# Four residual layers: attention or linear recurrence, then routed or gated feed-forward

A Trainium2 kernel in Tile, and a series of changes to it. Each change is traced through the code, then its result is given.

The kernel keeps all rows of x in SBUF as blocks of 512 rows, more than two of them, and carries them through four layers, each a token mixer followed by a feed-forward part. `pre_norm` normalizes a pair of blocks on VectorE, with the square root on ScalarE, and transposes them on TensorE through the "tr" bank, and ScalarE copies the result into `xT`. Attention makes a first pass of scores for row maxima, writes `q0` less these maxima into `qa`, then makes a second, key-by-query pass whose exponentials feed the value matmuls. Every PSUM tile is one bank, shared by tag: "mm" 2, "po" 1, "tr" 1, "s" 3 and "av" 1. Dependencies between tile accesses order the engines, and a tile keeps its slot from its first write until its last reader is done.

## The inputs

The reference program's inputs, by name, type and shape:

~~~text
L0_attn_x: float32 [16, 256, 128]
L0_attn_W_qkv: float32 [384, 128]
L0_attn_b_qkv: float32 [384]
L0_ffn_Wr: float32 [128, 8]
L0_ffn_W1: float32 [8, 128, 512]
L0_ffn_W2: float32 [8, 512, 128]
L1_attn_log_lambda_raw: float32 [128]
L1_attn_Wb: float32 [128, 128]
L1_attn_bb: float32 [128]
L1_attn_Wc: float32 [128, 128]
L1_attn_bc: float32 [128]
L1_attn_gamma: float32 [128]
L1_attn_beta: float32 [128]
L1_ffn_router_W: float32 [128, 15]
L1_ffn_router_b: float32 [15]
L1_ffn_sW1: float32 [128, 128]
L1_ffn_sb1: float32 [128]
L1_ffn_sW2: float32 [128, 128]
L1_ffn_sb2: float32 [128]
L1_ffn_eW1: float32 [15, 128, 128]
L1_ffn_eb1: float32 [15, 128]
L1_ffn_eW2: float32 [15, 128, 128]
L1_ffn_eb2: float32 [15, 128]
L2_attn_Wq: float32 [128, 128]
L2_attn_Wk: float32 [128, 128]
L2_attn_Wv: float32 [128, 128]
L2_ffn_Wr: float32 [128, 8]
L2_ffn_br: float32 [8]
L2_ffn_W1: float32 [8, 128, 512]
L2_ffn_b1: float32 [8, 512]
L2_ffn_W2: float32 [8, 512, 128]
L2_ffn_b2: float32 [8, 128]
L3_attn_W_attn: float32 [128, 384]
L3_attn_b_attn: float32 [384]
L3_attn_W_proj: float32 [128, 128]
L3_attn_b_proj: float32 [128]
L3_ffn_w_gate: int32 [384, 128]
L3_ffn_w_up: int32 [384, 128]
L3_ffn_w_down: int32 [128, 384]
~~~

## The kernel

This version passes the check below.

~~~python
import math
from contextlib import ExitStack
import numpy as np
import concourse.bass as bass
import concourse.bacc as bacc
import concourse.tile as tile
from concourse import mybir
from concourse.bass_utils import run_bass_kernel_spmd
from concourse.masks import make_identity
from concourse._compat import with_exitstack
F32 = mybir.dt.float32
I32 = mybir.dt.int32
AF = mybir.ActivationFunctionType
ALU = mybir.AluOpType
AX = mybir.AxisListType
PSUM = bass.MemoryType.PSUM
P = 128
T = 256
H = 16
D = 8
BT = 4
BLK = BT * P
E0, FF = 8, 512
E1 = 15
HID = 384
EPS = 1e-5
NEG = -1e30
ROWS = ("b_v0", "b_c", "gamma", "beta", "b_v3", "b_proj", "b_router", "b_r2")
def row_a(m):
    return 8 * ((m + 1) % 4)
def tables(nb):
    f = np.float32
    p = np.arange(P)
    strip, inner = p // 32, p % 32
    own = np.stack([(inner // 8) == m for m in range(4)], 1).astype(f)
    first = np.stack([inner == row_a(m) for m in range(4)], 1).astype(f)
    second = np.stack([inner == row_a(m) + 1 for m in range(4)], 1).astype(f)
    scale = f(1.0 / math.sqrt(D))
    t = {}
    freqs = (f(1.0) / f(10000.0) ** (np.arange(0, D, 2, dtype=f) / f(D))).astype(f)
    ang = np.arange(T, dtype=f)[:, None] * freqs[None, :]
    pair = (p % D) // 2
    t["cos"] = np.cos(ang).astype(f)[:, pair].T
    t["sin"] = np.sin(ang).astype(f)[:, pair].T * np.where(p % 2 == 0, f(-1), f(1))[:, None]
    ang2 = np.arange(nb, dtype=f)[:, None] * freqs[None, :]
    which, sign = (p % D) % (D // 2), np.where(p % D < D // 2, f(1), f(-1))
    turn = (np.cos(ang2).astype(f)[:, which] + np.sin(ang2).astype(f)[:, which] * sign).T
    t["qmask"] = own * scale
    t["kmask"] = own
    t["qmask2"] = (turn[:, :, None] * own[:, None, :] * scale).reshape(P, nb * 4)
    t["kmask2"] = (turn[:, :, None] * own[:, None, :]).reshape(P, nb * 4)
    t["krow"] = first
    t["zero"] = np.zeros((P, 1), f)
    slope = np.stack([0.5 ** (4 * strip + m + 1) for m in range(4)], 1).astype(f)
    t["qrow3"] = second * slope
    pos = np.arange(T, dtype=f)
    t["krow3"] = (first[:, :, None] + second[:, :, None] * pos).reshape(P, 4 * T)
    tri = np.where(p[None, :] <= p[:, None], f(0), f(NEG))
    t["mask3"] = np.concatenate([tri, np.zeros((P, P), f), tri], 1)
    t["upper"] = (p[:, None] < p[None, :]).astype(f)
    t["pick8"] = np.broadcast_to(np.arange(E0, 0, -1, dtype=f), (P, E0))
    t["pick15"] = np.broadcast_to(np.arange(E1, 0, -1, dtype=f), (P, E1))
    at, n = {}, 0
    for k, v in t.items():
        at[k] = (n, n + v.shape[1])
        n += v.shape[1]
    return np.ascontiguousarray(np.concatenate(list(t.values()), 1), dtype=f), at
@with_exitstack
def four_layers(ctx: ExitStack, tc: tile.TileContext, a: dict, out: bass.AP, at: dict):
    nc = tc.nc
    V, S, G, PE = nc.vector, nc.scalar, nc.gpsimd, nc.tensor
    N = a["x"].shape[0]
    NT = N // P
    NBLK = N // BLK
    CAP = max(math.ceil(N * 2 * 1.25 / E0), 1)
    const = ctx.enter_context(tc.tile_pool(name="const", bufs=1))
    wts = ctx.enter_context(tc.tile_pool(name="wts", bufs=1))
    work = ctx.enter_context(tc.tile_pool(name="work", bufs=2))
    small = ctx.enter_context(tc.tile_pool(name="small", bufs=3))
    ps = ctx.enter_context(tc.tile_pool(name="ps", bufs=1, space=PSUM))
    def bank(tag, bufs, name):
        return ps.tile([P, BLK], F32, tag=tag, bufs=bufs, name=name)
    def mm_bank(name):
        return bank("mm", 2, name)
    def po_bank(name):
        return bank("po", 1, name)
    def tr_bank(name):
        return bank("tr", 1, name)
    xb = [const.tile([P, BT, P], F32, tag=f"x{i}", name=f"x{i}") for i in range(NBLK)]
    def load_x(i):
        nc.sync.dma_start(
            xb[i], a["x"][i * BLK : (i + 1) * BLK, :].rearrange("(t p) d -> p t d", p=P)
        )
    def load(name, shape=None, src=None, dtype=F32, tag=None):
        src = a[name] if src is None else src
        t = wts.tile(list(shape or src.shape), dtype, tag=tag or name, name=name)
        nc.sync.dma_start(t, src)
        return t
    for i in range(NBLK):
        load_x(i)
    tab = load("tables")
    def c(name):
        return tab[:, at[name][0] : at[name][1]]
    cols = load("cols")
    rows_w = a["rows"].shape[1]
    rows = load("rows", (P, rows_w), a["rows"].partition_broadcast(P))
    row = {}
    n = 0
    for name in ROWS:
        w = {"b_router": E1, "b_r2": E0}.get(name, P)
        row[name] = rows[:, n : n + w]
        n += w
    def load_moe(l):
        w1 = load(f"W1_{l}", (P, E0, FF), a[f"W1_{l}"].rearrange("e d f -> d e f"), tag="moe1")
        w2 = load(
            f"W2_{l}", (P, E0, FF // P, P), a[f"W2_{l}"].rearrange("e (c p) d -> p e c d", p=P), tag="moe2"
        )
        return w1, w2
    wr0 = load("Wr_0")
    wa0 = load("attn_0")
    moe = {0: load_moe(0)}
    wbc = load("bc_1")
    wr1 = load("router_1")
    sw = load("shared_1")
    ew1 = load("eW1", (P, E1, P), a["eW1"].rearrange("e d h -> d e h"))
    ew2 = load("eW2", (P, E1, P), a["eW2"].rearrange("e h d -> h e d"))
    eb1 = load("eb1")
    eb2 = load("eb2")
    wa2 = load("attn_2")
    wr2 = load("Wr_2")
    b1_2 = load("b1_2")
    b2_2 = load("b2_2")
    wa3 = load("attn_3")
    wproj = load("proj_3")
    ident = const.tile([P, P], F32, tag="ident", name="ident")
    make_identity(nc, ident)
    ones = const.tile([P, P], F32, tag="ones", name="ones")
    V.memset(ones, 1.0)
    eps = const.tile([P, 1], F32, tag="eps", name="eps")
    V.memset(eps, EPS)
    vaug = []
    for i in range(2):
        t = const.tile([P, BT, H, 32], F32, tag=f"vaug{i}", name=f"vaug{i}")
        G.memset(t, 0.0)
        G.memset(t[:, :, :, D : D + 1], 1.0)
        vaug.append(t)
    maxs = const.tile([P, 2, 4, P], F32, tag="maxs", name="maxs")
    G.memset(maxs, 0.0)
    def normalize(srcs, dst_of, name):
        n = len(srcs) * BT
        mv = small.tile([P, n, 2], F32, tag="mv", name=f"mv_{name}")
        for i, src in enumerate(srcs):
            st = small.tile([P, BT, 6], F32, tag="bnst", name=f"bnst_{name}_{i}")
            for t in range(BT):
                V.bn_stats(st[:, t, :], src[:, t, :])
                V.bn_aggr(mv[:, i * BT + t, :], st[:, t, :])
        sd = small.tile([P, n], F32, tag="sd", name=f"sd_{name}")
        S.activation(sd, mv[:, :, 1], AF.Sqrt, bias=eps)
        rs = small.tile([P, n], F32, tag="rstd", name=f"rstd_{name}")
        V.reciprocal(rs, sd)
        for i, src in enumerate(srcs):
            dst = dst_of(i)
            for t in range(BT):
                k = i * BT + t
                V.tensor_scalar(
                    dst[:, t, :], src[:, t, :], mv[:, k, 0:1], rs[:, k : k + 1], ALU.subtract, ALU.mult
                )
    xn, xT = {}, {}
    def pre_norm(l, blks):
        for i in blks:
            xn[i] = work.tile([P, BT, P], F32, tag="xn", bufs=4, name=f"xn{l}_{i}")
        normalize([xb[i] for i in blks], lambda k: xn[blks[k]], f"{l}_{blks[0]}")
        for i in blks:
            tr = tr_bank(f"trx{l}_{i}")
            for t in range(BT):
                PE.transpose(tr[:, t * P : (t + 1) * P], xn[i][:, t, :], ident)
            xT[i] = work.tile([P, BLK], F32, tag="xT", bufs=8, name=f"xT{l}_{i}")
            S.copy(xT[i], tr)
    def route(l, n, ne, k, logits, bias, pick, gates):
        nm = f"{l}_{n}_{nc.next_id()}"
        def wide(tag):
            return small.tile([P, n, ne], F32, tag=tag, bufs=2 if tag == "cur" else 1, name=f"{tag}_{nm}")
        def thin(tag):
            return small.tile([P, n], F32, tag=tag, bufs=2, name=f"{tag}_{nm}")
        def over(x):
            return x.unsqueeze(2).to_broadcast([P, n, ne])
        def along(x):
            return x.unsqueeze(1).to_broadcast([P, n, ne])
        lg = wide("lg")
        if bias is None:
            V.tensor_copy(lg, logits)
        else:
            V.tensor_tensor(lg, logits, along(bias), ALU.add)
        mx = thin("mx")
        V.tensor_reduce(mx, lg, AX.X, ALU.max)
        V.tensor_tensor(lg, lg, over(mx), ALU.subtract)
        S.activation(lg, lg, AF.Exp)
        sm = thin("sm")
        V.tensor_reduce(sm, lg, AX.X, ALU.add)
        rs = thin("rs")
        V.reciprocal(rs, sm)
        pr = wide("pr")
        V.tensor_tensor(pr, lg, over(rs), ALU.mult)
        cur, sel = pr, None
        for i in range(k):
            mx = thin("mx")
            V.tensor_reduce(mx, cur, AX.X, ALU.max)
            key = wide("lg")
            V.tensor_tensor(key, cur, over(mx), ALU.is_equal)
            V.tensor_tensor(key, key, along(pick), ALU.mult)
            mk = thin("mk")
            V.tensor_reduce(mk, key, AX.X, ALU.max)
            hot = wide("hot")
            V.tensor_tensor(hot, key, over(mk), ALU.is_equal)
            if i < k - 1:
                nxt = wide("cur")
                V.scalar_tensor_tensor(nxt, hot, -2.0, cur, ALU.mult, ALU.add)
                cur = nxt
            if sel is None:
                sel = wide("sel")
                V.tensor_copy(sel, hot)
            else:
                V.tensor_tensor(sel, sel, hot, ALU.add)
        V.tensor_tensor(gates, pr, sel, ALU.mult)
    def capacity(g):
        def wide(name):
            return work.tile([P, E0, NT], F32, tag="hT", bufs=6, name=name)
        def over(x):
            return x.unsqueeze(2).to_broadcast([P, E0, NT])
        def total(x, name):
            part = small.tile([P, E0], F32, tag="cap_part", name=f"part_{name}")
            V.tensor_reduce(part, x, AX.X, ALU.add)
            tot = po_bank(f"tot_{name}")
            PE.matmul(tot[:, :E0], ones, part, start=True, stop=True)
            return tot[:, :E0]
        thr = const.tile([P, E0], I32, tag="cap_thr", name="cap_thr")
        V.memset(thr, 0)
        cmp = wide("cap_cmp")
        for bit in range(29, -1, -1):
            cand = small.tile([P, E0], I32, tag="cap_cand", name=f"cand{bit}")
            V.tensor_scalar(cand, thr, 1 << bit, None, ALU.bitwise_or)
            V.tensor_tensor(cmp, g, over(cand.bitcast(F32)), ALU.is_ge)
            tot = total(cmp, f"b{bit}")
            hit = small.tile([P, E0], I32, tag="cap_hit", name=f"hit{bit}")
            V.tensor_scalar(hit, tot, float(CAP), None, ALU.is_ge)
            V.scalar_tensor_tensor(thr, hit, bit, thr, ALU.logical_shift_left, ALU.bitwise_or)
        tf = over(thr.bitcast(F32))
        above = wide("cap_above")
        V.tensor_tensor(above, g, tf, ALU.is_gt)
        V.tensor_tensor(cmp, g, tf, ALU.is_equal)
        room = const.tile([P, E0], F32, tag="cap_room", name="cap_room")
        V.tensor_scalar(room, total(above, "above"), -1.0, float(CAP), ALU.mult, ALU.add)
        flat = cmp.rearrange("p e t -> p (e t)")
        sums = po_bank("cap_sums")
        PE.matmul(sums[:, : E0 * NT], ones, flat, start=True, stop=True)
        keep = wide("cap_keep")
        V.memset(keep, 1.0)
        V.memset(keep[:, :, 0:1], 0.0)
        run = wide("cap_run")
        runf = run.rearrange("p e t -> p (e t)")
        V.tensor_tensor_scan(
            runf, keep.rearrange("p e t -> p (e t)"), sums[:, : E0 * NT], 0.0, ALU.mult, ALU.add
        )
        V.tensor_tensor(runf, runf, sums[:, : E0 * NT], ALU.subtract)
        own = po_bank("cap_own")
        PE.matmul(own[:, : E0 * NT], c("upper"), flat, start=True, stop=True)
        V.tensor_tensor(runf, runf, own[:, : E0 * NT], ALU.add)
        V.tensor_tensor(run, run, over(room), ALU.is_lt)
        V.tensor_tensor(run, run, cmp, ALU.mult)
        V.tensor_tensor(run, run, above, ALU.add)
        V.tensor_tensor(g, g, run, ALU.mult)
    def project(w, i, name):
        pq = mm_bank(name)
        PE.matmul(pq, w, xT[i], start=True, stop=True)
        return pq
    def qk_block(l, i):
        got = []
        for s in range(2):
            f = work.tile([P, BLK], F32, tag=f"qk{s}", name=f"qk{s}_{l}_{i}")
            if l == 0:
                u = work.tile([P, BLK], F32, tag="rope", bufs=1, name=f"rope{s}_{i}")
                for k, (dst, ang) in enumerate(((f, "cos"), (u, "sin"))):
                    pq = project(wa0[:, (2 * s + k) * P : (2 * s + k + 1) * P], i, f"pqk{s}{k}_{i}")
                    V.scalar_tensor_tensor(
                        dst.rearrange("p (b t) -> p b t", t=T),
                        pq.rearrange("p (b t) -> p b t", t=T),
                        cols[:, 2 * s + k : 2 * s + k + 1],
                        c(ang).unsqueeze(1).to_broadcast([P, BLK // T, T]),
                        ALU.add,
                        ALU.mult,
                    )
                G.tensor_tensor(f, f, u, ALU.add)
            else:
                w = wa2 if l == 2 else wa3
                pq = project(w[:, s * P : (s + 1) * P], i, f"pqk{s}_{l}_{i}")
                if l == 2:
                    S.copy(f, pq)
                else:
                    S.activation(f, pq, AF.Identity, bias=cols[:, 4 + s : 5 + s])
            got.append(f)
        return got
    def values(l, i):
        w = {0: wa0[:, 4 * P : 5 * P], 2: wa2[:, 2 * P : 3 * P], 3: wa3[:, 2 * P : 3 * P]}[l]
        pv = mm_bank(f"pv{l}_{i}")
        for t in range(BT):
            PE.matmul(pv[:, t * P : (t + 1) * P], xT[i][:, t * P : (t + 1) * P], w, start=True, stop=True)
        va = vaug[i % 2]
        src = pv.rearrange("p (t h d) -> p t h d", t=BT, h=H)
        dst = va[:, :, :, 0:D]
        if l == 2:
            V.tensor_copy(dst, src)
        else:
            b = row[f"b_v{l}"].rearrange("p (h d) -> p h d", d=D)
            V.tensor_tensor(dst, src, b.unsqueeze(1).to_broadcast([P, BT, H, D]), ALU.add)
        return va
    def attention(l, i):
        qf, kf = qk_block(l, i)
        va = values(l, i)
        causal = l == 3
        if causal:
            G.tensor_tensor(
                xb[i], xb[i], row["b_proj"].unsqueeze(1).to_broadcast([P, BT, P]), ALU.add
            )
        for bb in range(BLK // T):
            b = i * (BLK // T) + bb
            nm = f"{l}_{b}"
            tk = slice(bb * T, (bb + 1) * T)
            q0 = work.tile([P, 4, T], F32, tag="q0", name=f"q0_{nm}")
            ka = work.tile([P, 4, T], F32, tag="ka", name=f"ka_{nm}")
            qm = c("qmask2")[:, b * 4 : b * 4 + 4] if l == 2 else c("qmask")
            km = c("kmask2")[:, b * 4 : b * 4 + 4] if l == 2 else c("kmask")
            for m in range(4):
                qrow = c("qrow3")[:, m : m + 1] if causal else c("zero")
                G.tensor_scalar(q0[:, m, :], qf[:, tk], qm[:, m : m + 1], qrow, ALU.mult, ALU.add)
                if causal:
                    V.scalar_tensor_tensor(
                        ka[:, m, :], kf[:, tk], km[:, m : m + 1],
                        c("krow3")[:, m * T : (m + 1) * T], ALU.mult, ALU.add,
                    )
                else:
                    G.tensor_scalar(
                        ka[:, m, :], kf[:, tk], km[:, m : m + 1], c("krow")[:, m : m + 1], ALU.mult, ALU.add
                    )
            mx = maxs
            qa = work.tile([P, 4, T], F32, tag="qa", bufs=1, name=f"qa_{nm}")
            for m in range(4):
                for j in range(4):
                    st = slice(32 * j, 32 * j + 32)
                    at_col = 32 * j + row_a(m)
                    s1 = bank("s", 3, f"s1_{nm}_{m}{j}")
                    if not causal:
                        for q in range(2):
                            PE.matmul(
                                s1[:, q * T : (q + 1) * T], q0[st, m, q * P : (q + 1) * P], ka[st, m, :],
                                start=True, stop=True,
                            )
                        V.tensor_reduce(
                            mx[:, :, m, at_col], s1.rearrange("p (q k) -> p q k", q=2), AX.X, ALU.max
                        )
                    else:
                        PE.matmul(s1[:, 0:P], q0[st, m, 0:P], ka[st, m, 0:P], start=True, stop=True)
                        PE.matmul(s1[:, P : P + T], q0[st, m, P:T], ka[st, m, :], start=True, stop=True)
                        for q, (lo, hi) in enumerate(((0, P), (P, P + T))):
                            junk = work.tile([P, T], F32, tag="junk", name=f"junk_{nm}_{m}{j}{q}")
                            V.tensor_tensor_reduce(
                                junk[:, : hi - lo], s1[:, lo:hi], c("mask3")[:, lo:hi], 1.0, -3e38,
                                ALU.add, ALU.max, mx[:, q, m, at_col : at_col + 1],
                            )
                if m % 2:
                    tr = tr_bank(f"trm_{nm}_{m}")
                    for k in range(2):
                        for q in range(2):
                            PE.transpose(
                                tr[:, k * T + q * P : k * T + (q + 1) * P], mx[:, q, m - 1 + k, :], ident
                            )
                    V.tensor_tensor(
                        qa[:, m - 1 : m + 1, :].rearrange("p m t -> p (m t)"),
                        q0[:, m - 1 : m + 1, :].rearrange("p m t -> p (m t)"),
                        tr, ALU.subtract,
                    )
            y = work.tile([P, 2, P], F32, tag="y", name=f"y_{nm}")
            for m in range(4):
                pr = []
                for j in range(4):
                    st = slice(32 * j, 32 * j + 32)
                    s2 = bank("s", 3, f"s2_{nm}_{m}{j}")
                    w = P + T if causal else 2 * T
                    PE.matmul(s2[:, 0:T], ka[st, m, 0:P], qa[st, m, :], start=True, stop=True)
                    PE.matmul(
                        s2[:, T:w], ka[st, m, P:T], qa[st, m, 2 * T - w :], start=True, stop=True
                    )
                    e = work.tile([P, 2 * T], F32, tag="e", bufs=5, name=f"e_{nm}_{m}{j}")
                    S.activation(e[:, :w], s2[:, :w], AF.Exp)
                    if causal:
                        dg = e.rearrange("p (g k) -> p g k", g=2)[:, :, 0:P]
                        G.affine_select(
                            dg, dg, pattern=[[0, 2], [1, P]], compare_op=ALU.is_ge, fill=0.0,
                            base=0, channel_multiplier=-1,
                        )
                    pr.append(e)
                av = bank("av", 1, f"av_{nm}_{m}")
                for k in range(2):
                    for j in range(4):
                        w0 = P if causal and k else 0
                        PE.matmul(
                            av[32 * j : 32 * j + 32, w0:T],
                            va[:, 2 * bb + k, 4 * j + m, :],
                            pr[j][:, k * T : k * T + T - w0],
                            start=k == 0, stop=k == 1,
                        )
                avs = work.tile([P, T], F32, tag="avs", name=f"avs_{nm}_{m}")
                V.tensor_copy(avs, av[:, :T])
                tr = tr_bank(f"tra_{nm}_{m}")
                for q in range(2):
                    PE.transpose(tr[:, q * P : (q + 1) * P], avs[:, q * P : (q + 1) * P], ident)
                t4 = tr[:, :T].rearrange("p (q j d) -> p q j d", q=2, d=32)
                rc = small.tile([P, 2, 4, 1], F32, tag="rc", name=f"rc_{nm}_{m}")
                V.reciprocal(rc, t4[:, :, :, D : D + 1])
                V.tensor_tensor(
                    y.rearrange("p q (j f) -> p q j f", f=32)[:, :, :, 8 * m : 8 * m + 8],
                    t4[:, :, :, 0:D], rc.to_broadcast([P, 2, 4, D]), ALU.mult,
                )
            xs = xb[i][:, 2 * bb : 2 * bb + 2, :]
            if not causal:
                G.tensor_tensor(xs, xs, y, ALU.add)
            else:
                tr = tr_bank(f"try_{nm}")
                for q in range(2):
                    PE.transpose(tr[:, q * P : (q + 1) * P], y[:, q, :], ident)
                yT = work.tile([P, T], F32, tag="yT", name=f"yT_{nm}")
                S.copy(yT, tr[:, :T])
                po = po_bank(f"poy_{nm}")
                for q in range(2):
                    PE.matmul(po[:, q * P : (q + 1) * P], yT[:, q * P : (q + 1) * P], wproj, start=True, stop=True)
                V.tensor_tensor(xs, xs, po[:, :T].rearrange("p (q d) -> p q d", q=2), ALU.add)
    def logits_of(i, w, ne, po, at_tile):
        for t in range(BT):
            k = at_tile + t
            PE.matmul(po[:, k * ne : (k + 1) * ne], xT[i][:, t * P : (t + 1) * P], w, start=True, stop=True)
    def add_gated(i, po, gate):
        for t in range(BT):
            V.scalar_tensor_tensor(
                xb[i][:, t, :], po[:, t * P : (t + 1) * P], gate(t), xb[i][:, t, :], ALU.mult, ALU.add
            )
    def experts(l, i, w1, w2, bias, gate):
        nf = FF // P
        for e in range(E0):
            hs = []
            for f in range(nf):
                hT = work.tile([P, BLK], F32, tag="hT", bufs=6, name=f"hT{l}_{i}_{e}{f}")
                hs.append(hT)
                ph = mm_bank(f"ph{l}_{i}_{e}{f}")
                PE.matmul(ph, w1[:, e, f * P : (f + 1) * P], xT[i], start=True, stop=True)
                if bias is None:
                    S.activation(hT, ph, AF.Relu)
                else:
                    S.activation(hT, ph, AF.Relu, bias=bias[:, e * nf + f : e * nf + f + 1])
            po = po_bank(f"po{l}_{i}_{e}")
            for t in range(BT):
                for f in range(nf):
                    PE.matmul(
                        po[:, t * P : (t + 1) * P], hs[f][:, t * P : (t + 1) * P], w2[:, e, f, :],
                        start=f == 0, stop=f == nf - 1,
                    )
            add_gated(i, po, lambda t: gate(e, t))
    def gates_T(l, i, g, ne):
        tr = tr_bank(f"trg{l}_{i}")
        for t in range(BT):
            PE.transpose(tr[:ne, t * P : (t + 1) * P], g[:, t, :], ident)
        gT = work.tile([ne, BLK], F32, tag="gT", bufs=1, name=f"gT{l}_{i}")
        V.tensor_copy(gT, tr[:ne, :])
        return gT
    def add_rows(i, po):
        xf = xb[i].rearrange("p t d -> p (t d)")
        V.tensor_tensor(xf, xf, po, ALU.add)
    g0 = const.tile([P, E0, NT], F32, tag="g0", name="g0")
    lg0 = bank("av", 1, "lg0")
    for i in range(0, NBLK, 2):
        blks = list(range(i, min(i + 2, NBLK)))
        pre_norm(0, blks)
        for k in blks:
            logits_of(k, wr0, E0, lg0, k * BT)
    route(
        0, NT, E0, 2, lg0[:, : NT * E0].rearrange("p (t e) -> p t e", e=E0), None, c("pick8"),
        g0.rearrange("p e t -> p t e"),
    )
    capacity(g0)
    for i in range(NBLK):
        attention(0, i)
        experts(0, i, *moe[0], None, lambda e, t, i=i: g0[:, e, i * BT + t : i * BT + t + 1])
    lam = const.tile([P, 3], F32, tag="lam", name="lam")
    S.activation(lam[:, 0:1], cols[:, 6:7], AF.Exp, scale=-1.0)
    V.tensor_scalar(lam[:, 0:1], lam[:, 0:1], 1.0, None, ALU.add)
    V.reciprocal(lam[:, 0:1], lam[:, 0:1])
    V.tensor_scalar(lam[:, 1:2], lam[:, 0:1], -1.0, 1.0, ALU.mult, ALU.add)
    V.tensor_tensor(lam[:, 2:3], lam[:, 1:2], cols[:, 7:8], ALU.mult)
    decay = const.tile([P, BLK], F32, tag="decay", name="decay")
    V.memset(decay, 1.0)
    V.tensor_scalar(decay, decay, lam[:, 0:1], None, ALU.mult)
    V.memset(decay.rearrange("p (b t) -> p b t", t=T)[:, :, 0:1], 0.0)
    def recurrence(blks):
        zs = {}
        for i in blks:
            pb = mm_bank(f"pb_{i}")
            PE.matmul(pb, wbc[:, 0:P], xT[i], start=True, stop=True)
            v = work.tile([P, BLK], F32, tag="qk0", name=f"v1_{i}")
            S.activation(v, pb, AF.Identity, bias=lam[:, 2:3], scale=lam[:, 1:2])
            h = work.tile([P, BLK], F32, tag="qk1", name=f"h1_{i}")
            V.tensor_tensor_scan(h, decay, v, 0.0, ALU.mult, ALU.add)
            po = po_bank(f"po1_{i}")
            for t in range(BT):
                PE.matmul(
                    po[:, t * P : (t + 1) * P], h[:, t * P : (t + 1) * P], wbc[:, P : 2 * P],
                    start=True, stop=True,
                )
            z = zs[i] = work.tile([P, BT, P], F32, tag="z", bufs=2, name=f"z_{i}")
            V.tensor_tensor(z, xn[i], po.rearrange("p (t d) -> p t d", t=BT), ALU.add)
            G.tensor_tensor(z, z, row["b_c"].unsqueeze(1).to_broadcast([P, BT, P]), ALU.add)
        normalize([zs[i] for i in blks], lambda k: zs[blks[k]], f"z_{blks[0]}")
        for i in blks:
            z = zs[i]
            G.tensor_tensor(z, z, row["gamma"].unsqueeze(1).to_broadcast([P, BT, P]), ALU.mult)
            G.tensor_tensor(z, z, row["beta"].unsqueeze(1).to_broadcast([P, BT, P]), ALU.add)
            G.tensor_tensor(xb[i], xb[i], z, ALU.add)
    def experts_1(i):
        lg = po_bank(f"lg1_{i}")
        logits_of(i, wr1, E1, lg, 0)
        cw = small.tile([P, BT, E1 + 1], F32, tag="cw", name=f"cw_{i}")
        V.memset(cw[:, :, E1 : E1 + 1], 1.0)
        route(
            1, BT, E1, 3, lg[:, : BT * E1].rearrange("p (t e) -> p t e", e=E1), row["b_router"],
            c("pick15"), cw[:, :, 0:E1],
        )
        cT = gates_T(1, i, cw, E1 + 1)
        for e in range(-1, E1):
            w1 = sw[:, 0:P] if e < 0 else ew1[:, e, :]
            w2 = sw[:, P : 2 * P] if e < 0 else ew2[:, e, :]
            b1 = cols[:, 8:9] if e < 0 else eb1[:, e : e + 1]
            ph = mm_bank(f"ph1_{i}_{e}")
            PE.matmul(ph, w1, xT[i], start=True, stop=True)
            hT = work.tile([P, BLK], F32, tag="hT", bufs=6, name=f"h1T_{i}_{e}")
            S.activation(hT, ph, AF.Relu, bias=b1)
            po = po_bank(f"po1_{i}_{e}")
            for t in range(BT):
                s = slice(t * P, (t + 1) * P)
                PE.matmul(po[:, s], hT[:, s], w2, start=True, stop=e >= 0)
                if e < 0:
                    PE.matmul(po[:, s], cT[:, s], eb2, start=False, stop=True)
            if e < 0:
                add_rows(i, po)
            else:
                add_gated(i, po, lambda t: cw[:, t, e : e + 1])
    for i in range(0, NBLK, 2):
        blks = list(range(i, min(i + 2, NBLK)))
        pre_norm(1, blks)
        recurrence(blks)
        for k in blks:
            experts_1(k)
    moe[2] = load_moe(2)
    for i in range(0, NBLK, 2):
        blks = list(range(i, min(i + 2, NBLK)))
        pre_norm(2, blks)
        for k in blks:
            attention(2, k)
            lg = po_bank(f"lg2_{k}")
            logits_of(k, wr2, E0, lg, 0)
            g = small.tile([P, BT, E0], F32, tag="g2", name=f"g2_{k}")
            route(
                2, BT, E0, 1, lg[:, : BT * E0].rearrange("p (t e) -> p t e", e=E0), row["b_r2"],
                c("pick8"), g,
            )
            gT = gates_T(2, k, g, E0)
            po = po_bank(f"pb2_{k}")
            for t in range(BT):
                s = slice(t * P, (t + 1) * P)
                PE.matmul(po[:, s], gT[:, s], b2_2, start=True, stop=True)
            add_rows(k, po)
            experts(2, k, *moe[2], b1_2, lambda e, t, g=g: g[:, t, e : e + 1])
    w3i = load("ffn_3", dtype=I32, tag="eW1")
    w3 = wts.tile([P, 3, HID], F32, tag="eW2", name="w3")
    V.tensor_scalar(w3, w3i.rearrange("p (s h) -> p s h", s=3), float(np.float32(1.0 / 127.0)), None, ALU.mult)
    nh = HID // P
    def gated(i):
        hs = []
        for f in range(nh):
            s = slice(f * P, (f + 1) * P)
            pg = project(w3[:, 0, s], i, f"pg_{i}_{f}")
            g = work.tile([P, BLK], F32, tag="hT", bufs=6, name=f"g3_{i}_{f}")
            S.activation(g, pg, AF.Silu)
            pu = project(w3[:, 1, s], i, f"pu_{i}_{f}")
            h = work.tile([P, BLK], F32, tag="hT", bufs=6, name=f"h3_{i}_{f}")
            V.tensor_tensor(h, pu, g, ALU.mult)
            hs.append(h)
        po = po_bank(f"po3_{i}")
        for t in range(BT):
            s = slice(t * P, (t + 1) * P)
            for f in range(nh):
                PE.matmul(po[:, s], hs[f][:, s], w3[:, 2, f * P : (f + 1) * P], start=f == 0, stop=f == nh - 1)
        add_rows(i, po)
    for i in range(0, NBLK, 2):
        blks = list(range(i, min(i + 2, NBLK)))
        pre_norm(3, blks)
        for k in blks:
            attention(3, k)
            gated(k)
            nc.sync.dma_start(
                out[k * BLK : (k + 1) * BLK, :].rearrange("(t p) d -> p t d", p=P), xb[k]
            )
def layout(i):
    cat, asc = np.concatenate, np.ascontiguousarray
    nb = i["L0_attn_x"].shape[0]
    swap = np.arange(P) ^ 1
    w, b = i["L0_attn_W_qkv"], i["L0_attn_b_qkv"]
    q, k, v = w[:P], w[P : 2 * P], w[2 * P :]
    bq, bk, bv = b[:P], b[P : 2 * P], b[2 * P :]
    b3 = i["L3_attn_b_attn"]
    a = {
        "x": i["L0_attn_x"].reshape(nb * T, P),
        "tables": tables(nb)[0],
        "cols": np.stack(
            [bq, bq[swap], bk, bk[swap], b3[:P], b3[P : 2 * P], i["L1_attn_log_lambda_raw"],
             i["L1_attn_bb"], i["L1_ffn_sb1"]], 1,
        ),
        "rows": cat(
            [bv, i["L1_attn_bc"], i["L1_attn_gamma"], i["L1_attn_beta"], b3[2 * P :], i["L3_attn_b_proj"],
             i["L1_ffn_router_b"], i["L2_ffn_br"]]
        )[None, :],
        "Wr_0": i["L0_ffn_Wr"],
        "attn_0": cat([q, q[swap], k, k[swap], v], 0).T,
        "W1_0": i["L0_ffn_W1"],
        "W2_0": i["L0_ffn_W2"],
        "bc_1": cat([i["L1_attn_Wb"], i["L1_attn_Wc"]], 0).T,
        "router_1": i["L1_ffn_router_W"],
        "shared_1": cat([i["L1_ffn_sW1"], i["L1_ffn_sW2"]], 1),
        "eW1": i["L1_ffn_eW1"],
        "eW2": i["L1_ffn_eW2"],
        "eb1": i["L1_ffn_eb1"].T,
        "eb2": cat([i["L1_ffn_eb2"], i["L1_ffn_sb2"][None, :]], 0),
        "attn_2": cat([i["L2_attn_Wq"], i["L2_attn_Wk"], i["L2_attn_Wv"]], 0).T,
        "Wr_2": i["L2_ffn_Wr"],
        "W1_2": i["L2_ffn_W1"],
        "b1_2": i["L2_ffn_b1"].reshape(E0 * FF // P, P).T,
        "W2_2": i["L2_ffn_W2"],
        "b2_2": i["L2_ffn_b2"],
        "attn_3": i["L3_attn_W_attn"],
        "proj_3": i["L3_attn_W_proj"],
        "ffn_3": cat(
            [i["L3_ffn_w_gate"].T, i["L3_ffn_w_up"].T,
             i["L3_ffn_w_down"].T.reshape(HID // P, P, P).transpose(1, 0, 2).reshape(P, HID)], 1,
        ),
    }
    return {n: asc(x) for n, x in a.items()}
def kernel(**inputs):
    inputs = {n: np.asarray(x) for n, x in inputs.items()}
    shape = inputs["L0_attn_x"].shape
    nc = bacc.Bacc("TRN2", target_bir_lowering=False, num_devices=1)
    arrays, args = {}, {}
    for name, x in layout(inputs).items():
        arrays[f"in_{name}"] = x
        args[name] = nc.dram_tensor(f"in_{name}", x.shape, mybir.dt.from_np(x.dtype), kind="ExternalInput").ap()
    out = nc.dram_tensor("out_0", (shape[0] * T, P), F32, kind="ExternalOutput").ap()
    with tile.TileContext(nc) as tc:
        four_layers(tc, args, out, tables(shape[0])[1])
    r = run_bass_kernel_spmd(nc, [arrays], core_ids=[0])
    return r.results[0]["out_0"].reshape(shape)
~~~

## The check

Each version is built for the chip and then run in the instruction-level simulator with its race detector on. The run must end, and the outputs must be finite and agree with the reference within bounds. A version can fail by a data race (a PSUM bank conflict among them), a semaphore race, a deadlock, NaN or inf, wrong values, a read of memory that it has not written, or a refusal by the build. The simulator fills memory that was never written with NaN and refuses most reads of bytes that still belong to an earlier tile. Tile gives a tile its slot at its first write; tiles of one tag take their slots in the order in which the code first writes them, while other ready work may be reordered; a deadlock over slots is found when the kernel is built.

## Change 1, to the kernel above

~~~diff
--- before.py
+++ after.py
@@ -398,7 +398,7 @@
                             base=0, channel_multiplier=-1,
                         )
                     pr.append(e)
-                av = bank("av", 1, f"av_{nm}_{m}")
+                av = tr_bank(f"av_{nm}_{m}")
                 for k in range(2):
                     for j in range(4):
                         w0 = P if causal and k else 0
~~~

The change takes the attention accumulator av from the single bank tagged "tr" instead of the one tagged "av". Two things are to be checked: whether avs has copied av out before the tra transposes need the same slot, and whether the matmuls that fill av depend on no later "tr" tile.

`V.tensor_copy(avs, av[:, :T])` is the only reader of `av`. The next "tr" tile in code order is the `tra` tile, and its transposes read `avs`, so its first write needs the finished copy. The copy needs only the eight value matmuls and one of the two `avs` slots, which the transposes of earlier `tra` tiles free. The slot passes from `av` to `tra`, and `tra` gives it up after the reciprocal and the multiply into `y`.

Those matmuls read `va`, which comes from an "mm" tile, and `pr[j]`, which comes from `s2`, `ka` and `qa`. `qa` needs the two `trm` tiles, written earlier at m = 1 and m = 3 and freed by the subtraction. The order on the single slot is trm, trm, then av and tra four times, with try last in layer 3. None waits for a later one.

Old contents of the bank do not matter. Each strip j writes its own 32-partition quadrant, `start=k == 0` overwrites columns 0 to T there, and k = 1 accumulates; the copy reads only those columns. The tags still sum to 2 + 1 + 1 + 3 + 1 = 8 banks, with "av" kept by `lg0`.

Verdict: it passes the check.

Result: the version passed the check.

## Change 2, to the kernel above

~~~diff
--- before.py
+++ after.py
@@ -57,6 +57,7 @@
     t["krow3"] = (first[:, :, None] + second[:, :, None] * pos).reshape(P, 4 * T)
     tri = np.where(p[None, :] <= p[:, None], f(0), f(NEG))
     t["mask3"] = np.concatenate([tri, np.zeros((P, P), f), tri], 1)
+    t["mask3t"] = tri.T
     t["upper"] = (p[:, None] < p[None, :]).astype(f)
     t["pick8"] = np.broadcast_to(np.arange(E0, 0, -1, dtype=f), (P, E0))
     t["pick15"] = np.broadcast_to(np.arange(E1, 0, -1, dtype=f), (P, E1))
@@ -344,28 +345,29 @@
             mx = maxs
             qa = work.tile([P, 4, T], F32, tag="qa", bufs=1, name=f"qa_{nm}")
             for m in range(4):
+                s1 = [bank("s", 4, f"s1_{nm}_{m}{j}") for j in range(4)]
+                for q in range(2):
+                    for j in range(4):
+                        st = slice(32 * j, 32 * j + 32)
+                        lo = q * P if causal else q * T
+                        w = P if causal and q == 0 else T
+                        PE.matmul(
+                            s1[j][:, lo : lo + w], q0[st, m, q * P : (q + 1) * P], ka[st, m, 0:w],
+                            start=True, stop=True,
+                        )
                 for j in range(4):
-                    st = slice(32 * j, 32 * j + 32)
                     at_col = 32 * j + row_a(m)
-                    s1 = bank("s", 3, f"s1_{nm}_{m}{j}")
                     if not causal:
-                        for q in range(2):
-                            PE.matmul(
-                                s1[:, q * T : (q + 1) * T], q0[st, m, q * P : (q + 1) * P], ka[st, m, :],
-                                start=True, stop=True,
-                            )
                         V.tensor_reduce(
-                            mx[:, :, m, at_col], s1.rearrange("p (q k) -> p q k", q=2), AX.X, ALU.max
+                            mx[:, :, m, at_col], s1[j].rearrange("p (q k) -> p q k", q=2), AX.X, ALU.max
                         )
-                    else:
-                        PE.matmul(s1[:, 0:P], q0[st, m, 0:P], ka[st, m, 0:P], start=True, stop=True)
-                        PE.matmul(s1[:, P : P + T], q0[st, m, P:T], ka[st, m, :], start=True, stop=True)
-                        for q, (lo, hi) in enumerate(((0, P), (P, P + T))):
-                            junk = work.tile([P, T], F32, tag="junk", name=f"junk_{nm}_{m}{j}{q}")
-                            V.tensor_tensor_reduce(
-                                junk[:, : hi - lo], s1[:, lo:hi], c("mask3")[:, lo:hi], 1.0, -3e38,
-                                ALU.add, ALU.max, mx[:, q, m, at_col : at_col + 1],
-                            )
+                        continue
+                    for q, (lo, hi) in enumerate(((0, P), (P, P + T))):
+                        junk = work.tile([P, T], F32, tag="junk", name=f"junk_{nm}_{m}{j}{q}")
+                        V.tensor_tensor_reduce(
+                            junk[:, : hi - lo], s1[j][:, lo:hi], c("mask3")[:, lo:hi], 1.0, -3e38,
+                            ALU.add, ALU.max, mx[:, q, m, at_col : at_col + 1],
+                        )
                 if m % 2:
                     tr = tr_bank(f"trm_{nm}_{m}")
                     for k in range(2):
~~~

The change adds a mask3t table and issues the first-pass score matmuls of all four strips into four s1 tiles before any maximum is taken. Two things are to be checked: whether the column ranges written to s1[j] match those the reductions read in both the causal and non-causal cases, and whether four "s" buffers fit in PSUM beside the other tags.

In the non-causal case `lo` is 0 or 256 and `w` is 256, so `s1[j]` is written in columns 0:256 and 256:512, and the reduction reads all 512 as two halves. In the causal case q = 0 writes 0:128 with keys 0:128, and q = 1 writes 128:384 with keys 0:256. The two reductions read 0:128 and 128:384. The ranges match in both cases.

Each tile from `bank` is one PSUM bank. "mm" takes 2, "po" 1, "tr" 1 and "av" 1; four for "s" makes nine against eight banks, so the second place fails.

An earlier obstacle stands in the same tag. In `attention(0, 0)` the list `s1 = [bank("s", 4, f"s1_{nm}_{m}{j}") for j in range(4)]` gives "s" four slots. The second pass is unchanged and asks for `s2 = bank("s", 3, f"s2_{nm}_{m}{j}")`. Tiles of one tag share one set of slots, so 3 cannot stand beside 4, and the build refuses this call while it traces the first attention block. The bank total is taken only when the whole pool is laid out, so it is not reached.

Verdict: the build refuses it.

Result: the version was refused by the build.

~~~text
AssertionError: In a pool, same tags must have the same bufs, align_bytes and offset, but bufs 3 != 4 or align_bytes 32 != 32 or offset None != None for s
  line 665, in kernel: four_layers(tc, args, out, tables(shape[0])[1])
  line 491, in four_layers: attention(0, i)
  line 388, in attention: s2 = bank("s", 3, f"s2_{nm}_{m}{j}")
  line 83, in bank: return ps.tile([P, BLK], F32, tag=tag, bufs=bufs, name=name)
~~~

## Change 3, on top of change 1

~~~diff
--- before.py
+++ after.py
@@ -344,28 +344,29 @@
             mx = maxs
             qa = work.tile([P, 4, T], F32, tag="qa", bufs=1, name=f"qa_{nm}")
             for m in range(4):
+                s1 = [bank("s", 4, f"s1_{nm}_{m}{j}") for j in range(4)]
+                for q in range(2):
+                    for j in range(4):
+                        st = slice(32 * j, 32 * j + 32)
+                        lo = q * P if causal else q * T
+                        w = P if causal and q == 0 else T
+                        PE.matmul(
+                            s1[j][:, lo : lo + w], q0[st, m, q * P : (q + 1) * P], ka[st, m, 0:w],
+                            start=True, stop=True,
+                        )
                 for j in range(4):
-                    st = slice(32 * j, 32 * j + 32)
                     at_col = 32 * j + row_a(m)
-                    s1 = bank("s", 3, f"s1_{nm}_{m}{j}")
                     if not causal:
-                        for q in range(2):
-                            PE.matmul(
-                                s1[:, q * T : (q + 1) * T], q0[st, m, q * P : (q + 1) * P], ka[st, m, :],
-                                start=True, stop=True,
-                            )
                         V.tensor_reduce(
-                            mx[:, :, m, at_col], s1.rearrange("p (q k) -> p q k", q=2), AX.X, ALU.max
+                            mx[:, :, m, at_col], s1[j].rearrange("p (q k) -> p q k", q=2), AX.X, ALU.max
                         )
-                    else:
-                        PE.matmul(s1[:, 0:P], q0[st, m, 0:P], ka[st, m, 0:P], start=True, stop=True)
-                        PE.matmul(s1[:, P : P + T], q0[st, m, P:T], ka[st, m, :], start=True, stop=True)
-                        for q, (lo, hi) in enumerate(((0, P), (P, P + T))):
-                            junk = work.tile([P, T], F32, tag="junk", name=f"junk_{nm}_{m}{j}{q}")
-                            V.tensor_tensor_reduce(
-                                junk[:, : hi - lo], s1[:, lo:hi], c("mask3")[:, lo:hi], 1.0, -3e38,
-                                ALU.add, ALU.max, mx[:, q, m, at_col : at_col + 1],
-                            )
+                        continue
+                    for q, (lo, hi) in enumerate(((0, P), (P, P + T))):
+                        junk = work.tile([P, T], F32, tag="junk", name=f"junk_{nm}_{m}{j}{q}")
+                        V.tensor_tensor_reduce(
+                            junk[:, : hi - lo], s1[j][:, lo:hi], c("mask3")[:, lo:hi], 1.0, -3e38,
+                            ALU.add, ALU.max, mx[:, q, m, at_col : at_col + 1],
+                        )
                 if m % 2:
                     tr = tr_bank(f"trm_{nm}_{m}")
                     for k in range(2):
@@ -381,16 +382,18 @@
             y = work.tile([P, 2, P], F32, tag="y", name=f"y_{nm}")
             for m in range(4):
                 pr = []
+                s2 = [bank("s", 4, f"s2_{nm}_{m}{j}") for j in range(4)]
+                w = P + T if causal else 2 * T
+                for k in range(2):
+                    for j in range(4):
+                        st = slice(32 * j, 32 * j + 32)
+                        PE.matmul(
+                            s2[j][:, k * T : w if k else T], ka[st, m, k * P : (k + 1) * P],
+                            qa[st, m, 2 * T - w if k else 0 :], start=True, stop=True,
+                        )
                 for j in range(4):
-                    st = slice(32 * j, 32 * j + 32)
-                    s2 = bank("s", 3, f"s2_{nm}_{m}{j}")
-                    w = P + T if causal else 2 * T
-                    PE.matmul(s2[:, 0:T], ka[st, m, 0:P], qa[st, m, :], start=True, stop=True)
-                    PE.matmul(
-                        s2[:, T:w], ka[st, m, P:T], qa[st, m, 2 * T - w :], start=True, stop=True
-                    )
                     e = work.tile([P, 2 * T], F32, tag="e", bufs=5, name=f"e_{nm}_{m}{j}")
-                    S.activation(e[:, :w], s2[:, :w], AF.Exp)
+                    S.activation(e[:, :w], s2[j][:, :w], AF.Exp)
                     if causal:
                         dg = e.rearrange("p (g k) -> p g k", g=2)[:, :, 0:P]
                         G.affine_select(
@@ -474,7 +477,7 @@
         xf = xb[i].rearrange("p t d -> p (t d)")
         V.tensor_tensor(xf, xf, po, ALU.add)
     g0 = const.tile([P, E0, NT], F32, tag="g0", name="g0")
-    lg0 = bank("av", 1, "lg0")
+    lg0 = tr_bank("lg0")
     for i in range(0, NBLK, 2):
         blks = list(range(i, min(i + 2, NBLK)))
         pre_norm(0, blks)
~~~

The change groups the s1 and s2 score matmuls over four "s" buffers and moves lg0 into the "tr" bank. Two things are to be checked: whether the key and query slices for s1[j] and s2[j] cover exactly the columns read later, and whether lg0 can hold the only "tr" slot across the block-pair loop while pre_norm transposes later blocks.

For `s1[j]` the non-causal writes are 0:256 and 256:512, and the reduction reads all 512 columns. The causal writes are 0:128 and 128:384, the two ranges that are reduced. For `s2[j]`, k = 0 writes 0:256 with keys 0:128 and all queries. k = 1 writes 256:512, or 256:384 in the causal case, where queries start at 2 * 256 - 384 = 128. The exponential reads `:w`, so 512 or 384 columns. These slices agree, both askers of "s" say 4, and 2 + 1 + 1 + 4 is eight banks.

`tr_bank` has one slot. After blocks 0 and 1 are transposed and copied out, the first logits matmul writes `lg0` and takes that slot. Its only reader is `V.tensor_copy(lg, logits)` in `route`, after the whole block-pair loop.

On the second trip the transposes of block 2 need the "tr" slot. The slot waits for the copy in `route`; the copy waits for block 2's logits; these wait for `xT[2]`; and `xT[2]` is copied from the very trx tile that has no slot. Nothing can break this circle, so the schedule deadlocks.

Verdict: it deadlocks.

Result: the version deadlocked.

~~~text
DeadlockException: Deadlock detected!
Tile cw_3_8136 (needed by I-8137, InstMemset from kernel.py::532) is waiting for a slot of tag 'cw' of pool 'small' (bufs=3); all of that tag's slots are held by cw_0_7208, cw_1_7480, cw_2_7864.
Tile trx0_2_233 (needed by I-234, InstMatmult from kernel.py::176) is waiting for a slot of tag 'tr' of pool 'ps' (bufs=1); all of that tag's slots are held by lg0_144.
Tile xn0_6_310 (needed by I-335, InstTensorScalarPtr from kernel.py::165) is waiting for a slot of tag 'xn' of pool 'work' (bufs=4); all of that tag's slots are held by xn0_2_200, xn0_3_201, xn0_4_255, xn0_5_256.
Tile W1_2_9715 (needed by I-9716, InstDMACopy from kernel.py::97) is waiting for a slot of tag 'moe1' of pool 'wts' (bufs=1); all of that tag's slots are held by W1_0_96.
[cut]
~~~

## Change 4, on top of change 1

~~~diff
--- before.py
+++ after.py
@@ -57,6 +57,7 @@
     t["krow3"] = (first[:, :, None] + second[:, :, None] * pos).reshape(P, 4 * T)
     tri = np.where(p[None, :] <= p[:, None], f(0), f(NEG))
     t["mask3"] = np.concatenate([tri, np.zeros((P, P), f), tri], 1)
+    t["mask3t"] = tri.T
     t["upper"] = (p[:, None] < p[None, :]).astype(f)
     t["pick8"] = np.broadcast_to(np.arange(E0, 0, -1, dtype=f), (P, E0))
     t["pick15"] = np.broadcast_to(np.arange(E1, 0, -1, dtype=f), (P, E1))
@@ -344,28 +345,29 @@
             mx = maxs
             qa = work.tile([P, 4, T], F32, tag="qa", bufs=1, name=f"qa_{nm}")
             for m in range(4):
+                s1 = [bank("s", 4, f"s1_{nm}_{m}{j}") for j in range(4)]
+                for q in range(2):
+                    for j in range(4):
+                        st = slice(32 * j, 32 * j + 32)
+                        lo = q * P if causal else q * T
+                        w = P if causal and q == 0 else T
+                        PE.matmul(
+                            s1[j][:, lo : lo + w], q0[st, m, q * P : (q + 1) * P], ka[st, m, 0:w],
+                            start=True, stop=True,
+                        )
                 for j in range(4):
-                    st = slice(32 * j, 32 * j + 32)
                     at_col = 32 * j + row_a(m)
-                    s1 = bank("s", 3, f"s1_{nm}_{m}{j}")
                     if not causal:
-                        for q in range(2):
-                            PE.matmul(
-                                s1[:, q * T : (q + 1) * T], q0[st, m, q * P : (q + 1) * P], ka[st, m, :],
-                                start=True, stop=True,
-                            )
                         V.tensor_reduce(
-                            mx[:, :, m, at_col], s1.rearrange("p (q k) -> p q k", q=2), AX.X, ALU.max
+                            mx[:, :, m, at_col], s1[j].rearrange("p (q k) -> p q k", q=2), AX.X, ALU.max
                         )
-                    else:
-                        PE.matmul(s1[:, 0:P], q0[st, m, 0:P], ka[st, m, 0:P], start=True, stop=True)
-                        PE.matmul(s1[:, P : P + T], q0[st, m, P:T], ka[st, m, :], start=True, stop=True)
-                        for q, (lo, hi) in enumerate(((0, P), (P, P + T))):
-                            junk = work.tile([P, T], F32, tag="junk", name=f"junk_{nm}_{m}{j}{q}")
-                            V.tensor_tensor_reduce(
-                                junk[:, : hi - lo], s1[:, lo:hi], c("mask3")[:, lo:hi], 1.0, -3e38,
-                                ALU.add, ALU.max, mx[:, q, m, at_col : at_col + 1],
-                            )
+                        continue
+                    for q, (lo, hi) in enumerate(((0, P), (P, P + T))):
+                        junk = work.tile([P, T], F32, tag="junk", bufs=1, name=f"junk_{nm}_{m}{j}{q}")
+                        V.tensor_tensor_reduce(
+                            junk[:, : hi - lo], s1[j][:, lo:hi], c("mask3")[:, lo:hi], 1.0, -3e38,
+                            ALU.add, ALU.max, mx[:, q, m, at_col : at_col + 1],
+                        )
                 if m % 2:
                     tr = tr_bank(f"trm_{nm}_{m}")
                     for k in range(2):
@@ -381,22 +383,23 @@
             y = work.tile([P, 2, P], F32, tag="y", name=f"y_{nm}")
             for m in range(4):
                 pr = []
+                s2 = [bank("s", 4, f"s2_{nm}_{m}{j}") for j in range(4)]
+                w = P + T if causal else 2 * T
+                for k in range(2):
+                    for j in range(4):
+                        st = slice(32 * j, 32 * j + 32)
+                        PE.matmul(
+                            s2[j][:, k * T : w if k else T], ka[st, m, k * P : (k + 1) * P],
+                            qa[st, m, 2 * T - w if k else 0 :], start=True, stop=True,
+                        )
                 for j in range(4):
-                    st = slice(32 * j, 32 * j + 32)
-                    s2 = bank("s", 3, f"s2_{nm}_{m}{j}")
-                    w = P + T if causal else 2 * T
-                    PE.matmul(s2[:, 0:T], ka[st, m, 0:P], qa[st, m, :], start=True, stop=True)
-                    PE.matmul(
-                        s2[:, T:w], ka[st, m, P:T], qa[st, m, 2 * T - w :], start=True, stop=True
-                    )
+                    if causal:
+                        dg = s2[j].rearrange("p (g k) -> p g k", g=2)[:, :, 0:P]
+                        V.tensor_tensor(
+                            dg, dg, c("mask3t").unsqueeze(1).to_broadcast([P, 2, P]), ALU.add
+                        )
                     e = work.tile([P, 2 * T], F32, tag="e", bufs=5, name=f"e_{nm}_{m}{j}")
-                    S.activation(e[:, :w], s2[:, :w], AF.Exp)
-                    if causal:
-                        dg = e.rearrange("p (g k) -> p g k", g=2)[:, :, 0:P]
-                        G.affine_select(
-                            dg, dg, pattern=[[0, 2], [1, P]], compare_op=ALU.is_ge, fill=0.0,
-                            base=0, channel_multiplier=-1,
-                        )
+                    S.activation(e[:, :w], s2[j][:, :w], AF.Exp)
                     pr.append(e)
                 av = tr_bank(f"av_{nm}_{m}")
                 for k in range(2):
@@ -474,7 +477,7 @@
         xf = xb[i].rearrange("p t d -> p (t d)")
         V.tensor_tensor(xf, xf, po, ALU.add)
     g0 = const.tile([P, E0, NT], F32, tag="g0", name="g0")
-    lg0 = bank("av", 1, "lg0")
+    lg0 = po_bank("lg0")
     for i in range(0, NBLK, 2):
         blks = list(range(i, min(i + 2, NBLK)))
         pre_norm(0, blks)
~~~

The change groups the score matmuls over four "s" buffers, applies the causal mask to s2 through a new mask3t table, gives junk one buffer, and moves lg0 to the "po" bank. Two things are to be checked: whether lg0 is read before another "po" tile needs its slot, and whether mask3t, with keys on partitions, masks exactly the future keys in both blocks of dg.

`lg0 = po_bank("lg0")` is the first "po" tile in code order. The loop that fills it runs only `pre_norm`, which uses "tr", and `logits_of`. `V.tensor_copy(lg, logits)` in `route` is its one reader. The next "po" tile is `tot` in `capacity`, whose input derives from `g0`, the output of that `route`; so the read comes first. With `lg0` and `av` both off "av", the tags are 2 + 1 + 1 + 4 = 8 banks, and s1 and s2 both ask for 4.

`tri[q, k]` is 0 for k <= q and `NEG` otherwise, so `tri.T` has keys on partitions and is 0 where key <= query. `s2[j]` has the same layout. The blocks of `dg` are columns 0:128, keys and queries 0 to 127, and 256:384, keys and queries 128 to 255: both diagonal. Columns 128:256 hold only past keys. The addition reads one PSUM tensor and one SBUF tensor, within the limit of one PSUM input in the Trainium skill's page "PSUM — Partial Sum Buffer".

The table adds 512 bytes a partition, and `junk` at `bufs=1` returns 1024.

Verdict: it passes the check.

Result: the version passed the check.

## Change 5, on top of change 4

~~~diff
--- before.py
+++ after.py
@@ -393,13 +393,14 @@
                             qa[st, m, 2 * T - w if k else 0 :], start=True, stop=True,
                         )
                 for j in range(4):
-                    if causal:
-                        dg = s2[j].rearrange("p (g k) -> p g k", g=2)[:, :, 0:P]
-                        V.tensor_tensor(
-                            dg, dg, c("mask3t").unsqueeze(1).to_broadcast([P, 2, P]), ALU.add
-                        )
                     e = work.tile([P, 2 * T], F32, tag="e", bufs=5, name=f"e_{nm}_{m}{j}")
                     S.activation(e[:, :w], s2[j][:, :w], AF.Exp)
+                    if causal:
+                        dg = e.rearrange("p (g k) -> p g k", g=2)[:, :, 0:P]
+                        G.affine_select(
+                            dg, dg, pattern=[[0, 2], [1, P]], compare_op=ALU.is_ge, fill=0.0,
+                            base=0, channel_multiplier=-1,
+                        )
                     pr.append(e)
                 av = tr_bank(f"av_{nm}_{m}")
                 for k in range(2):
~~~

The change drops the mask3t addition on s2 and instead zeroes the causal entries of e with affine_select after the exponential. Two things are to be checked: whether affine_select keeps exactly the keys at or before each query in both blocks of dg, and whether the exponential has written every column of e that dg and the av matmuls read.

`G.affine_select` has pattern `[[0, 2], [1, P]]`, base 0 and `channel_multiplier=-1`, so its test value is column minus partition in both blocks. Partitions of `e` are keys and columns are queries. Block 0 is columns 0:128, keys and queries 0 to 127; block 1 is columns 256:384, keys and queries 128 to 255. `ALU.is_ge` keeps query >= key and `fill=0.0` replaces the rest. Columns 128:256 hold keys 0 to 127 against later queries and need no mask. A large exponential of a future key is replaced, not multiplied, so it cannot reach `av`.

In the causal layer `w` is 384. The s2 matmuls write 0:256 and 256:384, and `S.activation(e[:, :w], s2[j][:, :w], AF.Exp)` writes 0:384 of `e`. `dg` lies inside that range. The av matmuls read 0:256 for k = 0 and 256:384 for k = 1, where `w0` is 128. Nothing reads 384:512.

`e` is an SBUF tile, so GpSimd may touch it. The accesses to `e` order exponential, select and matmul, and four `e` tiles fit its `bufs=5`.

Verdict: it passes the check.

Result: the version passed the check.
